# A change to a kernel

A Trainium2 kernel in raw Bass. Each change is traced through the code before it is run; then its result is given, and at the end why.

## The inputs

The reference program's inputs, by name, type and shape:

~~~text
x: float32 [2, 256, 512]
ctx_4096: float32 [2, 512, 512]
L0_attn_Wq: float32 [512, 4096]
L0_attn_bq: float32 [4096]
L0_attn_Wk: float32 [512, 4096]
L0_attn_bk: float32 [4096]
L0_attn_Wv: float32 [512, 4096]
L0_attn_bv: float32 [4096]
L0_attn_Wo: float32 [4096, 512]
L0_attn_bo: float32 [512]
L0_attn_gq: float32 [4096]
L0_attn_gk: float32 [4096]
L0_xattn_x1_scale: float32 [1]
L0_xattn_x1_zp: float32 [1]
L0_xattn_x2_scale: float32 [1]
L0_xattn_x2_zp: float32 [1]
L0_ffn_base_W: float32 [512, 512]
L0_ffn_base_b: float32 [512]
L0_ffn_router_W: float32 [15, 512]
L0_ffn_router_b: float32 [15]
L0_ffn_A: float32 [8, 16, 512]
L0_ffn_B: float32 [8, 512, 16]
L0_ffn_expert_map: int32 [15]
~~~

## The kernel

This version passes the check below. Parts that the changes do not touch are left out, as marked.

~~~python
from contextlib import ExitStack
import concourse.bass as bass
from concourse import mybir
F32 = mybir.dt.float32
F32R = mybir.dt.float32r
BF16 = mybir.dt.bfloat16
I32 = mybir.dt.int32
ALU = mybir.AluOpType
ACT = mybir.ActivationFunctionType
AX = mybir.AxisListType
P = 128
B, S, D = 2, 256, 512
T = B * S
NT = T // P
NC = D // P
SKV = 512
NH, DH = 32, 128
NP = NH // 2
NS = 2 * NH
PW = 2 * DH
INNER = NH * DH
NE, RK, NR = 8, 16, 15
RA = P + NR + 1
# ... lines 24 to 30 left out
def decoder_layer(nc, x, ctx_t, wk, wq, wv, wo, bk, bq, bv, bo, gk, gq, qscal, ra_w, base_b, router_b, bm_w,
                  expert_map, out):
    st = ExitStack()
    with st:
        def sem(name):
            return st.enter_context(nc.semaphore(name))
        def bank(name, shape, dt=F32):
# ... lines 38 to 48 left out
        def here(name, shape, dt, at=None):
            return place(name, shape, dt, at)[0]
        xnt_hi = here("xnt_hi", [P, NC, T], F32R)
        xnt_lo = here("xnt_lo", [P, NC, T], F32R)
        k_all, k_at = place("k_all", [P, NH, T], F32)
        q_all, q_at = place("q_all", [P, NH, T], F32)
# ... lines 55 to 62 left out
        o_hi = here("o_hi", [P, T], F32R)
        o_lo = here("o_lo", [P, T], F32R)
        wo_hi = here("wo_hi", [P, D], F32R)
        wo_lo = here("wo_lo", [P, D], F32R)
        raw, raw_at = place("raw", [P, 4, 512], F32)
        probs = here("probs", [P, 2, 2, S], F32, raw_at + 2 * 2048)
        w_hi = here("w_hi", [P, 2, NC * PW], F32R)
        w_lo = here("w_lo", [P, 2, NC * PW], F32R)
# ... lines 71 to 76 stand in the diff
        g_c = here("g_c", [P, NH], F32)
# ... lines 78 to 91 left out
        qc = here("qc", [P, 8], F32)
        assert top[0] <= nc.sbuf_usable_end, (top[0], nc.sbuf_usable_end)
        half = NT * PW * 4
# ... lines 95 to 100 left out
        KS = T * 4
        ctx_f = here("ctx_f", [P, B * NC, SKV], F32, q_at)
# ... lines 103 to 108 stand in the diff
        em_i = here("em_i", [P, NR], I32, k_at + 12 * KS + 64)
        bb_b = here("bb_b", [P, D], F32, k_at + 14 * KS)
        wo_30_hi = here("wo_30_hi", [P, D], F32R, k_at + 5 * KS)
        wo_30_lo = here("wo_30_lo", [P, D], F32R, k_at + 6 * KS)
        k_31_hi = here("k_31_hi", [P, T], F32R, k_at + 7 * KS)
# ... lines 114 to 126 stand in the diff
        emf = here("emf", [P, NR], F32, small_at)
# ... lines 128 to 140 left out
        rsd = here("rsd", [P, NT], F32, small_at + 5632)
# ... lines 142 to 146 left out
        wo_last_hi = here("wo_last_hi", [P, D], F32R, q_at + 22 * KS)
        wo_last_lo = here("wo_last_lo", [P, D], F32R, q_at + 23 * KS)
        wo_last_f = here("wo_last_f", [P, D], F32, k_at + 4 * KS)
        o_last_hi = here("o_last_hi", [P, T], F32R, q_at + 24 * KS)
        o_last_lo = here("o_last_lo", [P, T], F32R, q_at + 25 * KS)
        hwt_hi = here("hwt_hi", [P, NT, P], F32R, qh_at)
        hwt_lo = here("hwt_lo", [P, NT, P], F32R, ql_at)
        acc = [bank(f"acc{t}", [P, D]) for t in range(NT)]
        p_v = bank("p_v", [P, 2, PW])
        p_s = bank("p_s", [P, 2, S])
        p_t = bank("p_t", [P, 2, S])
# ... lines 158 to 167 stand in the diff
        ln_shift = sem("ln_shift")
# ... lines 169 to 173 left out
        w_hi_done = sem("w_hi_done")
        w_lo_dve = sem("w_lo_dve")
        w_lo_pool = sem("w_lo_pool")
# ... lines 177 to 192 left out
        exp_done = sem("exp_done")
# ... lines 194 to 197 left out
        pt_lo_done = sem("pt_lo_done")
        pv_done = sem("pv_done")
        o_hi_done = sem("o_hi_done")
        o_lo_done = sem("o_lo_done")
        v_ready = sem("v_ready")
        v_hi_done = sem("v_hi_done")
        v_lo_done = sem("v_lo_done")
# ... lines 205 to 208 left out
        ctx_back = sem("ctx_back")
# ... lines 210 to 214 left out
        map_landed = sem("map_landed")
# ... lines 216 to 221 stand in the diff
        wo_last_done = sem("wo_last_done")
# ... lines 223 to 230 stand in the diff
        linear_done = sem("linear_done")
        q1_done = sem("q1_done")
        q1t_ready = sem("q1t_ready")
# ... lines 234 to 242 stand in the diff
        base_b_added = sem("base_b_added")
# ... lines 244 to 257 left out
        hwt_lo_done = sem("hwt_lo_done")
# ... lines 259 to 267 stand in the diff
        def head(a, h):
# ... lines 269 to 277 left out
        def _(sp):
# ... lines 279 to 284 left out
            def load_heads(w, i, before):
                for r in range(4):
                    sp.wait_ge(w_lo_dve, before + 4 * i + r - 3)
                    sp.dma_start(raw[:, r, :], w[bass.ds(4 * i + r, 1)].rearrange("a p n -> (a p) n")
                                 ).then_inc(w_landed[r], 16)
            sp.dma_start(qs_b[:], qscal.partition_broadcast(P)).then_inc(qs_landed, 16)
            for i in range(1, NH // 4):
                load_heads(wk, i, 0)
                if i <= NT:
                    g = slice(2 * (i - 1), 2 * i)
                    sp.dma_start(ctx_f[:, g, :], ctx_t[:, g, :]).then_inc(ctx_landed[i - 1], 16)
                if i == NT:
                    sp.dma_start(bo_b[:], bo.partition_broadcast(P)).then_inc(x_bo_landed, 16)
                    for t in range(NT):
# ... lines 299 to 305 stand in the diff
                             ).then_inc(w_landed[n], 16)
            def load_wo(h):
                sp.dma_start(raw[:, 1, :], wo[bass.ds(h, 1)].rearrange("a p n -> (a p) n")
                             ).then_inc(w_landed[1], 16)
            for n in range(4):
                sp.wait_ge(w_lo_dve, U1 - 3 + n if n < 2 else U1 + n - 1)
# ... lines 312 to 330 left out
            sp.dma_start(ra_f[:], ra_w).then_inc(ra_landed, 16)
            sp.dma_start(bm_f[:], bm_w).then_inc(bm_landed, 16)
            sp.dma_start(bb_b[:], base_b.partition_broadcast(P)).then_inc(base_b_landed, 16)
            sp.dma_start(rb_b[:], router_b.partition_broadcast(P)).then_inc(router_b_landed, 16)
            sp.dma_start(em_i[:], expert_map.partition_broadcast(P)).then_inc(map_landed, 16)
            pair_loads(11)
# ... lines 337 to 342 stand in the diff
            for n, (t, cols, y) in enumerate(out_parts()):
# ... lines 344 to 384 stand in the diff
            pe.wait_ge(x3_normed, t + 1)
            for c in range(NC):
                mm = pe.transpose(acc[t][:, c * P:(c + 1) * P], xn[:, t, c * P:(c + 1) * P], ident[:])
            mm.then_inc(x3t_ready, 1)
        def low_rank(pe, t):
# ... lines 390 to 393 left out
            for c in range(NC):
                pe.matmul(acc[t][:, 0:2 * RA], xnt_hi[:, c, tt], ra_hl[:, c, :, :].rearrange("p g n -> p (g n)"),
                          start=(c == 0), stop=False, skip_group_check=True)
                mm = pe.matmul(acc[t][:, 0:RA], xnt_lo[:, c, tt], ra_hl[:, c, 0, :], start=False,
                               stop=(c == NC - 1), skip_group_check=True)
            mm.then_inc(low_rank_ready, 1)
        def base_out(pe, t, chunks=range(NC), halves=(0, 1)):
            tt = slice(t * P, (t + 1) * P)
            if t == 0 and chunks[0] == 0:
                pe.wait_ge(w_lo_pool, NS - 1)
            if t < 2:
                pe.wait_ge(x2_done, 3 + t)
# ... lines 406 to 412 stand in the diff
                for c in chunks:
                    hi, lo = [w[:, g, c * PW:(c + 1) * PW] for w in (w_hi, w_lo)]
# ... lines 415 to 418 left out
        def _(pe):
# ... lines 420 to 448 left out
            def project(i, r, before):
# ... lines 450 to 455 left out
                for c in range(NC):
                    pe.matmul(p_flat[2 + n], hi[:, c, :], xnt_hi[:, c, :], start=(c == 0), stop=False)
                    pe.matmul(p_flat[2 + n], lo[:, c, :], xnt_hi[:, c, :], start=False, stop=False)
                    mm = pe.matmul(p_flat[2 + n], hi[:, c, :], xnt_lo[:, c, :], start=False, stop=(c == NC - 1))
                mm.then_inc(proj_ready, 1)
            def sum_squares(sums, dst, n):
                pe.wait_ge(summed, n)
                for t in range(NT):
                    mm = pe.matmul(dst[:, t:t + 1], sums[:, t * P:(t + 1) * P], ones[:, 0:1],
                                   start=True, stop=True)
                mm.then_inc(ssq_ready, 1)
            first_unit()
            for r in range(1, 4):
                project(0, r, 0)
# ... lines 470 to 477 stand in the diff
            pe.wait_ge(diag_made, NT)
            pe.matmul(p_flat[1], ones[:], diag[:].rearrange("p t n -> p (t n)"), start=True, stop=True
# ... lines 480 to 483 left out
            def scores(h, b, s=None):
# ... lines 485 to 501 left out
            def transpose_probs(s, b):
                pe.wait_ge(p_normed, s + 1)
                for m in range(2):
                    for a in range(2):
                        mm = pe.transpose(p_t[:, m, a * P:(a + 1) * P],
                                          probs[:, b, a, m * P:(m + 1) * P], ident[:])
                mm.then_inc(pt_ready, 1)
# ... lines 509 to 523 left out
            def project_out(h, b):
                if b == 0:
                    pe.wait_ge(o_lo_done, h + 1)
                    pe.wait_ge(w_lo_pool, 2 * h + 2)
                for t in (2 * b, 2 * b + 1):
                    tt = slice(t * P, (t + 1) * P)
                    pe.matmul(acc[t][:], o_hi[:, tt], wo_hi[:], start=False, stop=False, skip_group_check=True)
                    pe.matmul(acc[t][:], o_lo[:, tt], wo_hi[:], start=False, stop=False, skip_group_check=True)
                    mm = pe.matmul(acc[t][:], o_hi[:, tt], wo_lo[:], start=False, stop=False,
# ... lines 533 to 559 stand in the diff
                mm.then_inc(pv_done, 1)
            def pair(p, par, first=False):
                for j in range(4):
# ... lines 563 to 571 left out
                    else:
                        v_tile(p + 1, j, 1 - par, w_lo_pool, 4 * p - 1)
                    if not (first and j < 2):
# ... lines 575 to 602 stand in the diff
            scores(0, 0)
            v_tile(0, 2, 0, w_lo_dve, U1 + 2)
# ... lines 605 to 610 left out
                pair(2 * i + 2, 0)
# ... lines 612 to 652 stand in the diff
                          ).then_inc(y_ready, 1)
        @block.scalar
        def _(act):
            def weights_hi(i, r, before, landed):
                u = before + 4 * i + r
                act.wait_ge(w_landed[r], 16 * (landed + i + 1))
                if not peeled(u, 0, 2):
                    act.wait_ge(proj_ready, u - 1)
                act.copy(w_hi[:, r % 2, 0:NC * DH], raw[:, r, :]).then_inc(w_hi_done, 1)
            def take(i, r, before, dst, bias):
# ... lines 663 to 671 left out
                else:
                    act.activation(head(dst, h), p_flat[2 + r % 2], ACT.Identity, bias=column(bias, h))
                    act.activation(square[:, r % 2, :], p_flat[2 + r % 2], ACT.Square, bias=column(bias, h)
# ... lines 675 to 680 stand in the diff
                               bias=x_bias[:, t:t + 1]).then_inc(ln_done_act, 1)
# ... lines 682 to 697 left out
            for r in range(4):
# ... lines 699 to 701 left out
                else:
                    if r == 2:
# ... lines 704 to 710 stand in the diff
            def pair_weights_hi(n, buf, half_, landed):
                act.wait_ge(w_landed[n], 16 * (NH // 2 + landed))
                act.copy(w_hi[:, buf, half_ * 512:(half_ + 1) * 512], raw[:, n, :]).then_inc(w_hi_done, 1)
            def split_k_hi(h):
                act.copy(k_hi[:], head(k_all, h)).then_inc(kq_hi, 1)
            def split_q_hi(h):
                act.copy(q_hi[:], head(q_all, h)).then_inc(kq_hi, 1)
            def v_half_hi(pair, e, par):
                act.wait_ge(v_ready, 2 * pair + e + 1)
                act.copy(v_hi[:, par, 2 * e:2 * e + 2, :], p_v[:]).then_inc(v_hi_done, 1)
            def exps(s, b, n):
                act.wait_ge(nb_done, s + 1)
                for a in range(2):
                    act.activation(probs[:, n, a, :], p_s[:, a, :], ACT.Exp, bias=nbias[:, n, a:a + 1],
                                   scale=rq_t[:, 2 * b + a:2 * b + a + 1], accum_out=rsum[:, n, a:a + 1]
                                   ).then_inc(exp_done, 1)
# ... lines 727 to 735 left out
            pair_weights_hi(0, 1, 0, 2)
            v_half_hi(0, 0, 0)
# ... lines 738 to 752 stand in the diff
                act.activation(o_hi[:], p_o[:], ACT.Identity, bias=column(bv_c, h - 1)).then_inc(o_hi_done, 1)
            def late_hi(n):
                if n == 0:
                    act.wait_ge(wo_last_landed, 16)
                    act.copy(wo_last_hi[:], wo_last_f[:]).then_inc(wo_last_hi_done, 1)
# ... lines 758 to 767 left out
            def probs_hi(s):
                act.wait_ge(pt_ready, s + 1)
                act.copy(pt_hi[:], p_t[:]).then_inc(pt_hi_done, 1)
            def pair(p, par):
                for j in range(4):
# ... lines 773 to 786 left out
                    if b == 1:
# ... lines 788 to 792 left out
                        act.copy(wo_hi[:], raw[:, 1, :]).then_inc(w_hi_done, 1)
                    else:
                        pair_weights_hi(0, par, j // 2, 3 + 2 * p + j // 2)
# ... lines 796 to 819 stand in the diff
                pair(2 * i + 1, 1)
# ... lines 821 to 824 left out
            def linear(t):
# ... lines 826 to 837 stand in the diff
                act.activation(xn[:, t, :], x_res[:, t, :], ACT.Identity, scale=rstd[:, t:t + 1],
                               bias=cb[:, t:t + 1]).then_inc(x3_normed, 1)
            def x3_hi(t):
# ... lines 841 to 861 stand in the diff
            normalise(3)
            x3_hi(2)
# ... lines 864 to 875 left out
        def _(pool):
# ... lines 877 to 910 left out
            def pair_chunk_lo(buf, half_, slot, n):
                cols = slice(half_ * 512, (half_ + 1) * 512)
                chunk_lo(w_lo[:, buf, cols], w_hi[:, buf, cols], slot, n)
# ... lines 914 to 927 left out
            def pair(p, par):
                for j in range(4):
# ... lines 930 to 935 left out
                    if peeled(p, NP - 5, NP - 4) and j == 0:
                        pool.memset(ones_b[:], 1.0).then_inc(ones_b_made, 1)
            def last_pair():
# ... lines 939 to 945 stand in the diff
                pair(2 * i + 2, 0)
# ... lines 947 to 957 stand in the diff
            pool.wait_ge(base_b_landed, 16)
            pool.wait_ge(x3_normed, NT)
            for t in range(NT):
                pool.tensor_tensor(x_res[:, t, :], x_res[:, t, :], bb_b[:], ALU.add).then_inc(base_b_added, 1)
        @block.vector
        def _(dve):
# ... lines 964 to 969 left out
            def later(ins):
                nonlocal links
                links += 1
                ins.then_inc(chain, 1)
                return links
            def done(n):
                dve.wait_ge(chain, n)
# ... lines 977 to 1011 left out
            def weights_lo(i, r, before):
                dve.wait_ge(w_hi_done, before + 4 * i + r + 1)
                n = r % 2
                dve.tensor_tensor(w_lo[:, n, 0:NC * DH], raw[:, r, :], w_hi[:, n, 0:NC * DH], ALU.subtract
                                  ).then_inc(w_lo_dve, 1)
# ... lines 1017 to 1043 left out
            def quantise_ctx(g, step):
                n = slice(2 * g, 2 * g + 2)
                c = ctx_f[:, n, :]
                if step == 0:
                    dve.wait_ge(ctx_landed[g], 16)
                    dve.tensor_scalar(c, c, qc[:, 1:2], qs_b[:, 3:4], ALU.mult, ALU.add).then_inc(ctx_step, 1)
                elif step == 1:
                    dve.wait_ge(ctx_step, 2 * g + 1)
                    dve.tensor_scalar(c, c, QMIN, QMAX, ALU.max, ALU.min).then_inc(ctx_step, 1)
                else:
# ... lines 1054 to 1059 stand in the diff
                dve.tensor_tensor(acc[t][:], xb[:, t, :], bo_b[:], ALU.add).then_inc(acc_seeded, 1)
            for i in range(1, NH // 4):
                for r in range(4):
                    weights_lo(i, r, 0)
                    n = 4 * (i - 1) + r - 3
                    if n < 0:
                        if r == 2:
# ... lines 1067 to 1079 stand in the diff
            dve.wait_ge(rms_done, 1)
            for t in range(NT):
                dve.tensor_scalar(diag[:, t, :], ident[:], rk_t[:, t:t + 1], None, ALU.mult).then_inc(diag_made, 1)
# ... lines 1083 to 1092 left out
            def slot_max(s, b, n):
                dve.wait_ge(scores_ready, s + 1)
                dve.tensor_reduce(nmax[:, n, :], p_s[:], AX.X, ALU.max, negate=True).then_inc(max_done, 1)
                dve.wait_ge(max_done, s + 1)
                dve.tensor_tensor(nbias[:, n, :], nmax[:, n, :], rq_t[:, 2 * b:2 * b + 2], ALU.mult
                                  ).then_inc(nb_done, 1)
            def slot_norm(s, n):
                dve.wait_ge(exp_done, 2 * s + 2)
                dve.reciprocal(rinv[:, n, :], rsum[:, n, :]).then_inc(rinv_done, 1)
                dve.wait_ge(rinv_done, s + 1)
                dve.tensor_scalar(probs[:, n, 0, :], probs[:, n, 0, :], rinv[:, n, 0:1], None, ALU.mult)
                dve.tensor_scalar(probs[:, n, 1, :], probs[:, n, 1, :], rinv[:, n, 1:2], None, ALU.mult
                                  ).then_inc(p_normed, 1)
            def v_half_lo(pair, e, par):
                dve.wait_ge(v_hi_done, 2 * pair + e + 1)
                dve.tensor_tensor(v_lo[:, par, 2 * e:2 * e + 2, :], p_v[:], v_hi[:, par, 2 * e:2 * e + 2, :],
                                  ALU.subtract).then_inc(v_lo_done, 1)
            def out_lo(h):
                dve.wait_ge(o_hi_done, h + 1)
                dve.scalar_tensor_tensor(out=o_lo[:], in0=p_o[:], scalar=column(bv_c, h), in1=o_hi[:],
                                         op0=ALU.add, op1=ALU.subtract).then_inc(o_lo_done, 1)
# ... lines 1114 to 1130 left out
            v_half_lo(0, 1, 0)
            def last_out_lo(n):
# ... lines 1133 to 1140 stand in the diff
                    dve.wait_ge(wo_last_hi_done, 1)
                    dve.tensor_tensor(wo_last_lo[:], wo_last_f[:], wo_last_hi[:], ALU.subtract
# ... lines 1143 to 1156 left out
            def probs_lo(s):
                dve.wait_ge(pt_hi_done, s + 1)
                dve.tensor_tensor(pt_lo[:], p_t[:], pt_hi[:], ALU.subtract).then_inc(pt_lo_done, 1)
# ... lines 1160 to 1189 left out
            def pair_coefficients(g):
                a = slice(2 * g, 2 * g + 2)
                dve.wait_ge(rstd_ready, g + 1)
                link(dve.tensor_scalar(cs[:, a], rstd[:, a], qc[:, 0:1], None, ALU.mult))
                link(dve.tensor_tensor(cm[:, a], mv[:, a, 0], cs[:, a], ALU.mult))
                dve.tensor_scalar(cb[:, a], cm[:, a], -1.0, qs_b[:, 1:2], ALU.mult, ALU.add).then_inc(coef_ready, 1)
# ... lines 1196 to 1214 stand in the diff
                return later(dve.bn_stats(stats[:, t, :], x_res[:, t, :]))
            def variance3(t, n):
                done(n)
                link(dve.bn_aggr(mv[:, t, :], stats[:, t, :]))
                dve.tensor_scalar(vare[:, t:t + 1], mv[:, t, 1:2], EPS_LN, None, ALU.add).then_inc(var_ready, 1)
            def bias3(t):
                dve.wait_ge(rstd_ready, 3 + t)
                dve.scalar_tensor_tensor(out=cb[:, t:t + 1], in0=mv[:, t, 0:1], scalar=-1.0,
                                         in1=rstd[:, t:t + 1], op0=ALU.mult, op1=ALU.mult).then_inc(coef_ready, 1)
            def x3_lo(t):
                dve.wait_ge(x3_hi_done, t + 1)
# ... lines 1226 to 1281 stand in the diff
                dve.wait_ge(low_rank_ready, t + 1)
# ... lines 1283 to 1373 left out
~~~

## The check

Each version is built for the chip and then run in the instruction-level simulator with its race detector on. The run must end, and the outputs must be finite and agree with the reference within bounds. A version can fail by a data race, a semaphore race, a deadlock, NaN or inf, wrong values, a read of memory that it has not written, or a refusal by the build. The simulator fills memory that was never written with NaN and refuses most reads of bytes that still belong to an earlier tile. The race detector takes semaphore waits and drains, with what follows from them, as order. Queue order serves between TensorE's matmuls and transposes, except in the row-tile case below; on another engine it does not order a compute instruction's write after an earlier compute instruction's read, whatever the distance. It also counts as data races, when nothing orders them, two engines on one PSUM bank and 32-partition quadrant, reads included; two matmuls from different row tiles of one tiling mode into one bank and quadrant; and two Pool instructions in which different Q7 cores both read or both write the same 16 partitions, the cores being counted from each operand's start partition. A wait on an engine's compute instruction covers its earlier compute instructions. Most reads of SBUF or PSUM bytes last written under another tensor's name are refused, padding included.

## Change 1, to the kernel above

~~~diff
--- before.py
+++ after.py
@@ -71,6 +71,7 @@
         ident = here("ident", [P, P], F32)
         ident_r = here("ident_r", [P, P], F32R)
         ones = here("ones", [P, P], F32)
+        ones_r = here("ones_r", [P, P], F32R)
         bk_c = here("bk_c", [P, NH], F32)
         bq_c = here("bq_c", [P, NH], F32)
         bv_c = here("bv_c", [P, NH], F32)
@@ -103,6 +104,10 @@
         ctx_k = here("ctx_k", [P, B * NC, SKV], BF16, q_at + 8 * KS)
         xb = here("xb", [P, NT, D], F32, q_at + 12 * KS)
         bo_b = here("bo_b", [P, D], F32, q_at + 20 * KS)
+        ctx_sum = here("ctx_sum", [P, B, SKV], F32R, q_at + 16 * KS)
+        ctx_part = here("ctx_part", [P, 2 * B, SKV], F32, q_at + 24 * KS)
+        corr_f = here("corr_f", [P, B, SKV], F32, q_at + 22 * KS)
+        corr_kept = nc.dram_tensor("corr_kept", (P, B, SKV), F32, kind="Internal").ap()
         ctx_kept = nc.dram_tensor("ctx_kept", (P, B * NC, SKV), BF16, kind="Internal").ap()
         x_res = here("x_res", [P, NT, D], F32, k_at)
         rb_b = here("rb_b", [P, NR], F32, k_at + 12 * KS)
@@ -114,13 +119,14 @@
         k_31_lo = here("k_31_lo", [P, T], F32R, k_at + 8 * KS)
         q_31_hi = here("q_31_hi", [P, T], F32R, k_at + 9 * KS)
         q_31_lo = here("q_31_lo", [P, T], F32R, k_at + 10 * KS)
+        o_30_hi = here("o_30_hi", [P, T], F32R, k_at + 11 * KS)
+        o_30_lo = here("o_30_lo", [P, T], F32R, k_at + 13 * KS)
         bm_f = here("bm_f", [P, D], F32, k_at + 15 * KS)
         ra_f = here("ra_f", [P, NC * RA], F32, k_at + 16 * KS)
         ctx_q = here("ctx_q", [P, B * NC, SKV], BF16, k_at + 18 * KS)
         xn = here("xn", [P, NT, D], F32, q_at)
         q1t = here("q1t", [P, NT, NC, P], BF16, q_at + 6 * KS)
-        corr_hi = here("corr_hi", [P, B, SKV], F32R, q_at + 8 * KS)
-        corr_lo = here("corr_lo", [P, B, SKV], F32R, q_at + 4 * KS)
+        corr = here("corr", [P, B, SKV], F32, q_at + 8 * KS)
         hw = here("hw", [P, NT, P], F32, q_at + 10 * KS)
         ones_b = here("ones_b", [P, P], BF16, q_at + 11 * KS)
         small_at = q_at + 12 * KS
@@ -158,10 +164,15 @@
         p_o = bank("p_o", [P, T])
         p_flat = [p_v[:].rearrange("p a b -> p (a b)"), p_s[:].rearrange("p a b -> p (a b)"),
                   p_t[:].rearrange("p a b -> p (a b)"), p_o[:]]
+        last_o_bank = [p_flat[3][:, 0:S], p_flat[0][:, 0:S]]
+        product_bank = [p_flat[3], p_flat[0], p_flat[3], p_flat[0]]
+        q1t_bank = [p_flat[1], p_flat[2], p_flat[1], p_flat[2]]
+        y_bank = [p_flat[3], p_flat[0], p_flat[1], p_flat[2]]
         x_landed = [sem(f"x_landed{t}") for t in range(NT)]
         const_landed = sem("const_landed")
         w_landed = [sem(f"w_landed{r}") for r in range(4)]
         consts_made = sem("consts_made")
+        ones_r_made = sem("ones_r_made")
         ln_rstd = sem("ln_rstd")
         ln_var = sem("ln_var")
         ln_done = sem("ln_done")
@@ -216,6 +227,12 @@
         wo_last_landed = sem("wo_last_landed")
         stored = sem("stored")
         ctx_step = sem("ctx_step")
+        sum_step = sem("sum_step")
+        ctx_summed = sem("ctx_summed")
+        col_sums_ready = sem("col_sums_ready")
+        corr_made = sem("corr_made")
+        corr_kept_out = sem("corr_kept_out")
+        corr_back = sem("corr_back")
         chain = sem("chain")
         acc_seeded = sem("acc_seeded")
         wo_last_hi_done = sem("wo_last_hi_done")
@@ -223,8 +240,6 @@
         x1_ready = sem("x1_ready")
         ones_b_made = sem("ones_b_made")
         ctx_quantised = sem("ctx_quantised")
-        col_sums_ready = sem("col_sums_ready")
-        col_part_done = sem("col_part_done")
         var_ready = sem("var_ready")
         rstd_ready = sem("rstd_ready")
         coef_ready = sem("coef_ready")
@@ -234,9 +249,6 @@
         q1t_out = sem("q1t_out")
         row_part_done = sem("row_part_done")
         product_ready = sem("product_ready")
-        col_lo_done = sem("col_lo_done")
-        col_part_added = sem("col_part_added")
-        x1_kept = sem("x1_kept")
         row_sums_ready = sem("row_sums_ready")
         x2_done = sem("x2_done")
         x3_normed = sem("x3_normed")
@@ -259,9 +271,9 @@
         y_ready = sem("y_ready")
         out_done = sem("out_done")
         def last_halves():
-            return [p_flat[NT - 1][:, 0:PW], acc[1][:, 0:PW]]
+            return [y_bank[NT - 1][:, 0:PW], acc[1][:, 0:PW]]
         def out_parts():
-            whole = [(t, slice(0, D), p_flat[t]) for t in range(NT - 1)]
+            whole = [(t, slice(0, D), y_bank[t]) for t in range(NT - 1)]
             return whole + [(NT - 1, slice(g * PW, (g + 1) * PW), half) for g, half in enumerate(last_halves())]
         def peeled(n, first, end):
             return isinstance(n, int) and first <= n < end
@@ -299,7 +311,11 @@
                         sp.dma_start(xb[:, t, :], x[t]).then_inc(x_bo_landed, 16)
             sp.wait_ge(ctx_quantised, B * NC // 2)
             sp.dma_start(ctx_kept, ctx_k[:]).then_inc(ctx_kept_out, 16)
-            with sp.Fori(0, NH // 4) as i:
+            load_heads(wq, 0, NH)
+            load_heads(wq, 1, NH)
+            sp.wait_ge(corr_made, B)
+            sp.dma_start(corr_kept, corr_f[:]).then_inc(corr_kept_out, 16)
+            with sp.Fori(2, NH // 4) as i:
                 load_heads(wq, i, NH)
             def load_wv(pair, c, n):
                 sp.dma_start(raw[:, n, :], wv[bass.ds(2 * pair + c, 1)].rearrange("a p n -> (a p) n")
@@ -337,6 +353,8 @@
             sp.wait_ge(scores_ready, 2 * 22)
             sp.wait_ge(ctx_kept_out, 16)
             sp.dma_start(ctx_q[:], ctx_kept).then_inc(ctx_back, 16)
+            sp.wait_ge(corr_kept_out, 16)
+            sp.dma_start(corr[:], corr_kept).then_inc(corr_back, 16)
             for p in range(12, NP - 1):
                 pair_loads(p)
             pair_loads(NP - 1)
@@ -344,41 +362,36 @@
                 sp.wait_ge(out_done, n + 1)
                 sp.dma_start(out[t][:, cols], xn[:, t, cols]).then_inc(stored, 16)
             sp.wait_ge(stored, 16 * (NT + 1))
-        def column_sums(pe, b):
-            if b == 0:
-                pe.wait_ge(ctx_back, 16)
-                pe.wait_ge(ones_b_made, 1)
+        def transpose_q1(pe, t):
+            if t == 0:
+                pe.wait_ge(exp_done, 2 * NS)
+            elif t == 1:
+                pe.wait_ge(pt_lo_done, NS)
+            else:
+                pe.wait_ge(q1t_out, t - 1)
+            pe.wait_ge(q1_done, t + 1)
             for c in range(NC):
-                mm = pe.matmul(p_flat[b], ones_b[:], ctx_q[:, b * NC + c, :], start=(c == 0), stop=(c == NC - 1))
-            mm.then_inc(col_sums_ready, 1)
-        def add_column_part(pe, t):
-            if t % 2 == 0:
-                pe.wait_ge(col_lo_done, t // 2 + 1)
-            pe.wait_ge(linear_done, t + 1)
-            pe.matmul(acc[t][:], ident_r[:], corr_hi[:, t // 2, :], start=False, stop=False, skip_group_check=True)
-            pe.matmul(acc[t][:], ident_r[:], corr_lo[:, t // 2, :], start=False, stop=True, skip_group_check=True
-                      ).then_inc(col_part_added, 1)
-        def transpose_q1(pe, t):
-            pe.wait_ge(q1_done, t + 1)
-            if t >= 2:
-                pe.wait_ge(q1t_out, t - 1)
-            for c in range(NC):
-                mm = pe.transpose(p_flat[2 + t % 2][:, c * P:(c + 1) * P], xn[:, t, c * P:(c + 1) * P], ident[:])
+                mm = pe.transpose(q1t_bank[t][:, c * P:(c + 1) * P], xn[:, t, c * P:(c + 1) * P], ident[:])
             mm.then_inc(q1t_ready, 1)
         def quant_product(pe, t):
+            if t == 0:
+                pe.wait_ge(ctx_back, 16)
+                pe.wait_ge(o_lo_done, NH + 1)
+            elif t == 1:
+                pe.wait_ge(o_lo_done, NH + 2)
+            else:
+                pe.wait_ge(x2_done, t - 1)
             pe.wait_ge(q1t_out, t + 1)
-            if t >= 2:
-                pe.wait_ge(x2_done, t - 1)
-            elif t == 1:
-                pe.wait_ge(col_lo_done, 2)
             for c in range(NC):
-                mm = pe.matmul(p_flat[t % 2], q1t[:, t, c, :], ctx_q[:, t // 2 * NC + c, :], start=(c == 0),
+                mm = pe.matmul(product_bank[t], q1t[:, t, c, :], ctx_q[:, t // 2 * NC + c, :], start=(c == 0),
                                stop=(c == NC - 1))
             mm.then_inc(product_ready, 1)
         def row_sums(pe):
+            pe.wait_ge(q1t_out, NT)
+            pe.wait_ge(ones_b_made, 1)
             for t in range(NT):
                 for c in range(NC):
-                    mm = pe.matmul(p_flat[3][:, t:t + 1], q1t[:, t, c, :], ones_b[:, 0:1],
+                    mm = pe.matmul(q1t_bank[3][:, t:t + 1], q1t[:, t, c, :], ones_b[:, 0:1],
                                    start=(c == 0), stop=(c == NC - 1))
             mm.then_inc(row_sums_ready, 1)
         def transpose_x3(pe, t):
@@ -406,7 +419,7 @@
             elif t == 3:
                 pe.wait_ge(row_part_done, 1)
             if t < NT - 1:
-                groups = [(p_flat[t].rearrange("p (g n) -> p g n", g=2), slice(0, 2))]
+                groups = [(y_bank[t].rearrange("p (g n) -> p g n", g=2), slice(0, 2))]
             else:
                 groups = [(last_halves()[g], slice(g, g + 1)) for g in halves]
             for dst, g in groups:
@@ -470,8 +483,13 @@
             with pe.Fori(1, NH // 4) as i:
                 for r in range(4):
                     project(i, r, 0)
+            pe.wait_ge(ones_r_made, 1)
+            for b in range(B):
+                pe.wait_ge(ctx_summed, b + 1)
+                pe.matmul(p_flat[b], ones_r[:], ctx_sum[:, b, :], start=True, stop=True).then_inc(col_sums_ready, 1)
             project(0, 0, NH)
             project(0, 1, NH)
+            pe.wait_ge(corr_made, B)
             sum_squares(acc_k, p_flat[0], NH)
             project(0, 2, NH)
             project(0, 3, NH)
@@ -533,27 +551,27 @@
                                    skip_group_check=True)
                 if b == 1:
                     mm.then_inc(wo_used, 1)
-            def project_last(n):
+            def project_last(n, tiles=range(2)):
                 w, b = n % 2, n // 2
                 pe.wait_ge(o_lo_done, NH - 1 + n)
                 if w == 0:
                     pe.wait_ge(w_lo_pool, NS - 3)
                 else:
                     pe.wait_ge(wo_last_done, 1)
-                oh, ol, wh, wl = ((o_hi, o_lo, wo_30_hi, wo_30_lo), (o_last_hi, o_last_lo, wo_last_hi, wo_last_lo))[w]
-                for t in (2 * b, 2 * b + 1):
+                oh, ol, wh, wl = ((o_30_hi, o_30_lo, wo_30_hi, wo_30_lo),
+                                  (o_last_hi, o_last_lo, wo_last_hi, wo_last_lo))[w]
+                for t in [2 * b + i for i in tiles]:
                     tt = slice(t * P, (t + 1) * P)
                     pe.matmul(acc[t][:], oh[:, tt], wh[:], start=False, stop=False, skip_group_check=True)
                     pe.matmul(acc[t][:], ol[:, tt], wh[:], start=False, stop=False, skip_group_check=True)
                     mm = pe.matmul(acc[t][:], oh[:, tt], wl[:], start=False, stop=(w == 1), skip_group_check=True)
                     if w == 1:
                         mm.then_inc(x1_ready, 1)
-            def probs_v(s, within, b, par, half):
+            def probs_v(s, within, b, par, dst):
                 pe.wait_ge(pt_lo_done, s + 1)
                 for m in range(2):
                     cols = slice(within * DH, (within + 1) * DH)
                     vh, vl = v_hi[:, par, 2 * b + m, cols], v_lo[:, par, 2 * b + m, cols]
-                    dst = p_o[:, half * S:(half + 1) * S]
                     pe.matmul(dst, vh, pt_hi[:, m, :], start=(m == 0), stop=False)
                     pe.matmul(dst, vl, pt_hi[:, m, :], start=False, stop=False)
                     mm = pe.matmul(dst, vh, pt_lo[:, m, :], start=False, stop=(m == 1))
@@ -575,28 +593,39 @@
                         project_out(h - 1, b)
                     if j == 0:
                         pe.wait_ge(v_lo_done, 2 * p + 2)
-                    probs_v(s, j // 2, b, par, b)
+                    probs_v(s, j // 2, b, par, p_o[:, b * S:(b + 1) * S])
+            def last_scores(s):
+                j = s - (NS - 4)
+                scores(NH - 2 + j % 2, j // 2, s)
+            def last_probs_v(s):
+                j = s - (NS - 4)
+                probs_v(s, j % 2, j // 2, 1, last_o_bank[j % 2])
             def last_pair():
-                for j in range(4):
-                    s = NS - 4 + j
-                    if j < 3:
-                        scores(NH - 2 + (j + 1) % 2, (j + 1) // 2, s + 1)
-                    transpose_probs(s, j % 2)
-                    if j == 0:
-                        v_tile(NP - 1, 3, 1, w_lo_pool, 0, range(NC - 1, NC))
-                    if j == 3:
-                        column_sums(pe, 0)
-                    if j < 2:
-                        project_out(NH - 3, j)
-                    if j > 0:
-                        project_last(j - 1)
-                    if j == 0:
-                        pe.wait_ge(v_lo_done, NH - 1)
-                    if j == 2:
-                        pe.wait_ge(v_lo_done, NH)
-                    probs_v(s, j % 2, j // 2, 1, j % 2)
-                column_sums(pe, 1)
-                project_last(3)
+                s = NS - 4
+                last_scores(s + 1)
+                transpose_probs(s, 0)
+                v_tile(NP - 1, 3, 1, w_lo_pool, 0, range(NC - 1, NC))
+                last_scores(s + 2)
+                pe.wait_ge(v_lo_done, NH - 1)
+                pe.wait_ge(o_lo_done, NH - 2)
+                last_probs_v(s)
+                transpose_probs(s + 1, 1)
+                project_out(NH - 3, 0)
+                pe.wait_ge(v_lo_done, NH)
+                last_probs_v(s + 1)
+                last_scores(s + 3)
+                transpose_probs(s + 2, 0)
+                project_last(0)
+                project_last(1)
+                last_probs_v(s + 2)
+                transpose_probs(s + 3, 1)
+                project_out(NH - 3, 1)
+                pe.wait_ge(o_lo_done, NH)
+                last_probs_v(s + 3)
+                project_last(2)
+                project_last(3, range(0, 1))
+                transpose_q1(pe, 0)
+                project_last(3, range(1, 2))
             v_tile(0, 0, 0, w_lo_dve, U1 + 2)
             v_tile(0, 1, 0, w_lo_dve, U1 + 2)
             sum_squares(acc_q, p_flat[2], U1)
@@ -612,41 +641,34 @@
             for p in range(NP - 5, NP - 1):
                 pair(p, p % 2)
             last_pair()
-            transpose_q1(pe, 0)
-            add_column_part(pe, 0)
-            add_column_part(pe, 1)
             quant_product(pe, 0)
             transpose_q1(pe, 1)
             quant_product(pe, 1)
-            add_column_part(pe, 2)
             transpose_q1(pe, 2)
-            add_column_part(pe, 3)
             transpose_q1(pe, 3)
+            transpose_x3(pe, 0)
             quant_product(pe, 2)
-            transpose_x3(pe, 0)
             quant_product(pe, 3)
+            low_rank(pe, 0)
+            transpose_x3(pe, 1)
+            base_out(pe, 0)
+            transpose_x3(pe, 2)
             row_sums(pe)
-            transpose_x3(pe, 1)
-            low_rank(pe, 0)
-            base_out(pe, 0, range(0, 2))
-            transpose_x3(pe, 2)
-            base_out(pe, 0, range(2, NC))
             transpose_x3(pe, 3)
             low_rank(pe, 1)
             low_rank(pe, 2)
             low_rank(pe, 3)
             base_out(pe, 1)
             base_out(pe, 2)
+            base_out(pe, 3, halves=(0,))
             pe.wait_ge(hw_done, 1)
             for t in range(NT):
                 mm = pe.transpose(acc[0][:, t * P:(t + 1) * P], hw[:, t, :], ident[:])
             mm.then_inc(hwt_ready, 1)
-            base_out(pe, 3, halves=(0,))
+            base_out(pe, 3, halves=(1,))
             pe.wait_ge(rab_lo_done, 2)
             pe.wait_ge(hwt_lo_done, 1)
             for n, (t, cols, y) in enumerate(out_parts()):
-                if n == NT:
-                    base_out(pe, 3, halves=(1,))
                 pe.matmul(y, hwt_hi[:, t, :], bm_hi[:, cols], start=False, stop=False, skip_group_check=True)
                 pe.matmul(y, hwt_lo[:, t, :], bm_hi[:, cols], start=False, stop=False, skip_group_check=True)
                 pe.matmul(y, hwt_hi[:, t, :], bm_lo[:, cols], start=False, stop=True, skip_group_check=True
@@ -675,6 +697,7 @@
                                    ).then_inc(squared, 1)
             act.wait_ge(consts_made, 1)
             act.copy(ident_r[:], ident[:])
+            act.copy(ones_r[:], ones[:]).then_inc(ones_r_made, 1)
             def normalise_x(t):
                 act.wait_ge(ln_shift, t // 2 + 1)
                 act.activation(xin[:, t, :], xin[:, t, :], ACT.Identity, scale=rstd[:, t:t + 1],
@@ -704,7 +727,12 @@
                         act.wait_ge(acc_seeded, NT)
                         act.wait_ge(ctx_kept_out, 16)
                     take(0, r - 2, NH, q_all, bq_c)
-            with act.Fori(1, NH // 4) as i:
+            with act.Fori(1, 3) as i:
+                for r in range(4):
+                    weights_hi(i, r, NH, NH // 4)
+                    take(i if r >= 2 else i - 1, (r - 2) % 4, NH, q_all, bq_c)
+            act.wait_ge(corr_kept_out, 16)
+            with act.Fori(3, NH // 4) as i:
                 for r in range(4):
                     weights_hi(i, r, NH, NH // 4)
                     take(i if r >= 2 else i - 1, (r - 2) % 4, NH, q_all, bq_c)
@@ -738,15 +766,11 @@
             pair_weights_hi(1, 1, 1, 2)
             exps(0, 0, 0)
             v_half_hi(0, 1, 0)
-            def column_part(b):
-                act.wait_ge(col_sums_ready, b + 1)
-                act.activation(corr_hi[:, b, :], p_flat[b], ACT.Copy, scale=qc[:, 3:4]
-                               ).then_inc(col_part_done, 1)
             def last_out_hi(n):
                 act.wait_ge(pv_done, NS - 3 + n)
                 cols = slice(n // 2 * S, (n // 2 + 1) * S)
                 h = NH - 2 + n % 2
-                act.activation((o_hi, o_last_hi)[n % 2][:, cols], p_o[:, n % 2 * S:(n % 2 + 1) * S], ACT.Identity,
+                act.activation((o_30_hi, o_last_hi)[n % 2][:, cols], last_o_bank[n % 2], ACT.Identity,
                                bias=bv_c[:, h:h + 1]).then_inc(o_hi_done, 1)
             def head_out_hi(h):
                 act.wait_ge(pv_done, 2 * h)
@@ -796,24 +820,23 @@
                     if b == 1 and peeled(s, 47, 56):
                         late_hi((s - 47) // 2)
             def last_pair():
-                p = NP - 1
-                for j in range(4):
-                    s = NS - 4 + j
-                    if j == 0:
-                        head_out_hi(NH - 2)
-                    else:
-                        last_out_hi(j - 1)
-                    probs_hi(s)
-                    if j < 3:
-                        exps(s + 1, (j + 1) // 2, (j + 1) % 2)
-                    if j == 0:
-                        act.wait_ge(w_landed[1], 16 * (NH // 2 + 3 + 2 * p))
-                        act.copy(wo_30_hi[:], raw[:, 1, :]).then_inc(w_hi_done, 1)
-                        v_half_hi(NP - 1, 1, 1)
-                        pair_weights_hi(0, 1, 0, 3 + 2 * p)
-                    elif j == 2:
-                        pair_weights_hi(0, 1, 1, 4 + 2 * p)
-                column_part(0)
+                s = NS - 4
+                landed = 3 + 2 * (NP - 1)
+                head_out_hi(NH - 2)
+                probs_hi(s)
+                exps(s + 1, 0, 1)
+                v_half_hi(NP - 1, 1, 1)
+                act.wait_ge(w_landed[1], 16 * (NH // 2 + landed))
+                act.copy(wo_30_hi[:], raw[:, 1, :]).then_inc(w_hi_done, 1)
+                last_out_hi(0)
+                probs_hi(s + 1)
+                exps(s + 2, 1, 0)
+                pair_weights_hi(0, 1, 0, landed)
+                last_out_hi(1)
+                probs_hi(s + 2)
+                exps(s + 3, 1, 1)
+                probs_hi(s + 3)
+                last_out_hi(2)
                 last_out_hi(3)
             pair(0, 0)
             with act.Fori(0, (NP - 6) // 2) as i:
@@ -826,12 +849,9 @@
                 act.wait_ge(coef_ready, t // 2 + 1)
                 act.activation(xn[:, t, :], acc[t][:], ACT.Relu, scale=cs[:, t:t + 1], bias=cb[:, t:t + 1]
                                ).then_inc(linear_done, 1)
-            def keep_x1(t):
-                act.wait_ge(col_part_added, t + 1)
-                act.copy(x_res[:, t, :], acc[t][:]).then_inc(x1_kept, 1)
             def q1_out(t):
                 act.wait_ge(q1t_ready, t + 1)
-                act.activation(q1t[:, t, :, :].rearrange("p c n -> p (c n)"), p_flat[2 + t % 2], ACT.Identity,
+                act.activation(q1t[:, t, :, :].rearrange("p c n -> p (c n)"), q1t_bank[t], ACT.Identity,
                                bias=qc[:, 7:8]).then_inc(q1t_out, 1)
             def normalise(t):
                 act.wait_ge(coef_ready, 3 + t)
@@ -841,21 +861,17 @@
                 act.wait_ge(x3t_ready, t + 1)
                 act.copy(xnt_hi[:, :, t * P:(t + 1) * P], acc[t][:].rearrange("p (c n) -> p c n", c=NC)
                          ).then_inc(x3_hi_done, 1)
-            column_part(1)
             linear(0)
             linear(1)
+            pair_weights_hi(0, 1, 1, 3 + 2 * (NP - 1) + 1)
             q1_out(0)
-            keep_x1(0)
-            keep_x1(1)
             q1_out(1)
             linear(2)
             linear(3)
-            keep_x1(2)
+            normalise(0)
             q1_out(2)
-            normalise(0)
+            x3_hi(0)
             q1_out(3)
-            x3_hi(0)
-            keep_x1(3)
             normalise(1)
             x3_hi(1)
             normalise(2)
@@ -939,7 +955,6 @@
                 n = 4 + 4 * (NP - 1)
                 chunk_lo(wo_30_lo[:], wo_30_hi[:], 1, n)
                 pair_chunk_lo(1, 0, 0, n + 1)
-                pair_chunk_lo(1, 1, 0, n + 2)
             pair(0, 0)
             with pool.Fori(0, (NP - 6) // 2) as i:
                 pair(2 * i + 1, 1)
@@ -947,11 +962,14 @@
             for p in range(NP - 5, NP - 1):
                 pair(p, p % 2)
             last_pair()
-            for g in range(2):
+            def pair_rstd(g):
                 pool.wait_ge(var_ready, g + 1)
                 pool.tensor_tensor(rstd[:, 2 * g:2 * g + 2], vare[:, 2 * g:2 * g + 2], mhalf[:, 0:2], ALU.pow
                                    ).then_inc(rstd_ready, 1)
+            pair_rstd(0)
             mark_experts()
+            pair_chunk_lo(1, 1, 0, 4 + 4 * (NP - 1) + 2)
+            pair_rstd(1)
             for t in range(NT):
                 pool.wait_ge(var_ready, 3 + t)
                 pool.tensor_tensor(rstd[:, t:t + 1], vare[:, t:t + 1], mhalf[:, 0:1], ALU.pow).then_inc(rstd_ready, 1)
@@ -1054,6 +1072,19 @@
                     dve.wait_ge(ctx_step, 2 * g + 2)
                     dve.tensor_scalar(ctx_k[:, n, :], c, ROUND, ROUND + MID, ALU.add, ALU.subtract
                                       ).then_inc(ctx_quantised, 1)
+            def sum_ctx(b, step):
+                if step < 2:
+                    dve.wait_ge(ctx_quantised, 2 * b + step + 1)
+                    n = b * NC + 2 * step
+                    dve.tensor_tensor(ctx_part[:, 2 * b + step, :], ctx_k[:, n, :], ctx_k[:, n + 1, :], ALU.add
+                                      ).then_inc(sum_step, 1)
+                else:
+                    dve.wait_ge(sum_step, 2 * b + 2)
+                    dve.tensor_tensor(ctx_sum[:, b, :], ctx_part[:, 2 * b, :], ctx_part[:, 2 * b + 1, :], ALU.add
+                                      ).then_inc(ctx_summed, 1)
+            def make_corr(b):
+                dve.wait_ge(col_sums_ready, b + 1)
+                dve.tensor_scalar(corr_f[:, b, :], p_flat[b], qc[:, 3:4], None, ALU.mult).then_inc(corr_made, 1)
             def seed_acc(t):
                 if t == 0:
                     dve.wait_ge(x_bo_landed, 16 * (NT + 1))
@@ -1067,13 +1098,18 @@
                             quant_constants()
                     elif n < 12:
                         quantise_ctx(n // 3, n % 3)
-                    elif n < 24 and n % 3 == 0:
-                        seed_acc(n // 3 - 4)
+                    elif n < 18:
+                        sum_ctx((n - 12) // 3, n % 3)
+                    elif n < 22:
+                        seed_acc(n - 18)
             def mean_squares(src, n):
                 dve.wait_ge(ssq_ready, n)
                 dve.tensor_scalar(ssq[:], src[:, 0:NT], 1.0 / INNER, EPS_RMS, ALU.mult, ALU.add
                                   ).then_inc(ssq_out, 1)
-            for r in range(3):
+            weights_lo(0, 0, NH)
+            make_corr(0)
+            make_corr(1)
+            for r in range(1, 3):
                 weights_lo(0, r, NH)
             mean_squares(p_flat[0], 1)
             weights_lo(0, 3, NH)
@@ -1133,8 +1169,8 @@
                 dve.wait_ge(o_hi_done, NH - 1 + n)
                 cols = slice(n // 2 * S, (n // 2 + 1) * S)
                 h = NH - 2 + n % 2
-                dve.scalar_tensor_tensor(out=(o_lo, o_last_lo)[n % 2][:, cols], in0=p_o[:, n % 2 * S:(n % 2 + 1) * S],
-                                         scalar=bv_c[:, h:h + 1], in1=(o_hi, o_last_hi)[n % 2][:, cols],
+                dve.scalar_tensor_tensor(out=(o_30_lo, o_last_lo)[n % 2][:, cols], in0=last_o_bank[n % 2],
+                                         scalar=bv_c[:, h:h + 1], in1=(o_30_hi, o_last_hi)[n % 2][:, cols],
                                          op0=ALU.add, op1=ALU.subtract).then_inc(o_lo_done, 1)
             def late_lo(n):
                 if n == 0:
@@ -1196,19 +1232,19 @@
             def quantise(t):
                 dve.wait_ge(linear_done, t + 1)
                 dve.tensor_scalar(xn[:, t, :], xn[:, t, :], QMAX, ROUND, ALU.min, ALU.add).then_inc(q1_done, 1)
-            def second_sum(t):
-                dve.wait_ge(x1_kept, t + 1)
+            def add_correction(t):
+                if t == 0:
+                    dve.wait_ge(corr_back, 16)
+                dve.wait_ge(linear_done, t + 1)
+                return later(dve.tensor_tensor(x_res[:, t, :], acc[t][:], corr[:, t // 2, :], ALU.add))
+            def second_sum(t, n):
+                done(n)
                 dve.wait_ge(product_ready, t + 1)
-                dve.scalar_tensor_tensor(out=x_res[:, t, :], in0=p_flat[t % 2], scalar=qc[:, 2:3],
+                dve.scalar_tensor_tensor(out=x_res[:, t, :], in0=product_bank[t], scalar=qc[:, 2:3],
                                          in1=x_res[:, t, :], op0=ALU.mult, op1=ALU.add).then_inc(x2_done, 1)
-            def column_lo(b):
-                dve.wait_ge(col_part_done, b + 1)
-                dve.scalar_tensor_tensor(out=corr_lo[:, b, :], in0=p_flat[b], scalar=qc[:, 3:4],
-                                         in1=corr_hi[:, b, :], op0=ALU.mult, op1=ALU.subtract
-                                         ).then_inc(col_lo_done, 1)
             def row_part():
                 dve.wait_ge(row_sums_ready, 1)
-                dve.tensor_scalar(rsd[:], p_flat[3][:, 0:NT], qc[:, 5:6], qc[:, 6:7], ALU.mult, ALU.add
+                dve.tensor_scalar(rsd[:], q1t_bank[3][:, 0:NT], qc[:, 5:6], qc[:, 6:7], ALU.mult, ALU.add
                                   ).then_inc(row_part_done, 1)
             def stats3(t):
                 dve.wait_ge(x2_done, t + 1)
@@ -1226,56 +1262,58 @@
                 tt = slice(t * P, (t + 1) * P)
                 dve.tensor_tensor(xnt_lo[:, :, tt], acc[t][:].rearrange("p (c n) -> p c n", c=NC),
                                   xnt_hi[:, :, tt], ALU.subtract).then_inc(x3_lo_done, 1)
-            out_lo(NH - 3)
             slot_max(NS - 3, 0, 1)
             probs_lo(NS - 4)
+            out_lo(NH - 3)
             slot_norm(NS - 3, 1)
+            slot_max(NS - 2, 1, 0)
+            v_half_lo(NP - 1, 1, 1)
+            probs_lo(NS - 3)
             last_out_lo(0)
-            slot_max(NS - 2, 1, 0)
-            probs_lo(NS - 3)
             slot_norm(NS - 2, 0)
-            v_half_lo(NP - 1, 1, 1)
+            slot_max(NS - 1, 1, 1)
             last_out_lo(1)
-            slot_max(NS - 1, 1, 1)
             probs_lo(NS - 2)
+            slot_norm(NS - 1, 1)
             stats1(0)
-            slot_norm(NS - 1, 1)
-            last_out_lo(2)
-            probs_lo(NS - 1)
             n = stats1(1)
             pair_variance(0, n)
-            column_lo(0)
+            probs_lo(NS - 1)
+            last_out_lo(2)
+            pair_coefficients(0)
             last_out_lo(3)
-            pair_coefficients(0)
-            column_lo(1)
             quantise(0)
+            c0 = add_correction(0)
             stats1(2)
+            quantise(1)
             n = stats1(3)
             pair_variance(1, n)
-            quantise(1)
-            second_sum(0)
+            c1 = add_correction(1)
+            second_sum(0, c0)
+            n0 = stats3(0)
             pair_coefficients(1)
-            n0 = stats3(0)
             variance3(0, n0)
+            second_sum(1, c1)
             quantise(2)
-            second_sum(1)
             bias3(0)
+            n1 = stats3(1)
             quantise(3)
-            n1 = stats3(1)
             variance3(1, n1)
-            second_sum(2)
+            c2 = add_correction(2)
+            c3 = add_correction(3)
             bias3(1)
+            x3_lo(0)
+            second_sum(2, c2)
             n2 = stats3(2)
+            second_sum(3, c3)
             variance3(2, n2)
-            x3_lo(0)
-            second_sum(3)
-            bias3(2)
             n3 = stats3(3)
             variance3(3, n3)
+            bias3(2)
             x3_lo(1)
             bias3(3)
+            x3_lo(2)
             row_part()
-            x3_lo(2)
             x3_lo(3)
             dve.wait_ge(router_b_landed, 16)
             def logits(t):
~~~

### Trace

1. Hunks, in order.
- SBUF: `ones_r`; `ctx_sum` (q_at+16·KS), `ctx_part` (+24), `corr_f` (+22), DRAM `corr_kept`; `o_30_hi/lo` (k_at+11, +13); `corr` (q_at+8) replaces `corr_hi/lo`.
- Bank lists `last_o_bank`, `product_bank`, `q1t_bank`, `y_bank`; seven semaphores added or moved, four removed.
- SP: wq groups 0 and 1 peeled; `corr_f` stored; `corr` reloaded.
- PE: `column_sums` and `add_column_part` removed; waits of `transpose_q1`, `quant_product`, `row_sums` changed; column sums after the K loop; `last_pair` and tail reordered.
- ACT: `ones_r` copy; Q loop split at 3; `last_pair` and tail reordered.
- Pool: one `pair_chunk_lo` moved.
- DVE: `sum_ctx`, `make_corr`, `add_correction`; tail reordered.

2. Layout, KS = 2048 bytes. `ctx_k` (8·512·2 bytes) is slots 8–11. `xb` (4·512·4) would be slots 12–15, `ctx_sum` 16–17, `bo_b` 20, `corr_f` 22–23, `ctx_part` 24–27. No overlap among them. All alias heads of `q_all`. The first Q `take` follows `acc_seeded` ≥ NT; DVE issues `sum_ctx` (n = 12..17) before `seed_acc` (n = 18..21), so that wait covers the `ctx_part` accesses. `act.wait_ge(corr_kept_out, 16)` stands before group 3, and `Fori(1, 3)` writes heads up to 9. Heads 16, 17, 22, 23 come later; corr_kept_out follows corr_made, which follows col_sums_ready, so PE's read of `ctx_sum` is covered too.

3. Could these waits lock? `seed_acc(3)` is n = 21, i = 7, r = 0, inside the loop (maximum n = 24). `make_corr` needs col_sums_ready, which PE raises after the K loop, needing ones_r_made and ctx_summed. `weights_lo(0,0,NH)` before it needs ACT's first wq copy, loaded by SP after `ctx_quantised`. SP's `load_heads(wq,1,NH)` waits on w_lo_dve ≤ 36, reached from group 0. The chain is acyclic.

4. Column sums write `p_flat[0]`, `p_flat[1]`; `project` uses 2 and 3. `pe.wait_ge(corr_made, B)` precedes `sum_squares` into `p_flat[0]`, and the later `diag` matmul into `p_flat[1]`. Any earlier use of banks 0 and 1 is left out, as is `first_unit`. `ones_r` and `ctx_sum` are both F32R, each written under that name by ACT and DVE; integer sums of four quantised values are small.

5. `corr` reload at q_at+8..9 follows `scores_ready` ≥ 44, past heads 8 and 9. `o_30_hi` at k_at+11 and `o_30_lo` at +13 avoid `rb_b`/`em_i` (12) and `bb_b` (14). `add_correction(0)` waits on corr_back.

6. Last pair, s = 60. PE order: scores 61, T60, v_tile, scores 62, PV60, T61, project_out(29,0), PV61, scores 63, T62, last(0), last(1), PV62, T63, project_out(29,1), PV63. The waits inside `scores` are left out. Does scores 62 before PV60 lock? It needs exps(61), which ACT issues after `probs_hi(60)` and `head_out_hi(30)`; that waits pv_done ≥ 60, met by PV59. DVE: `slot_max(61)`, `probs_lo(60)`, `out_lo(29)`, `slot_norm(61)`, `slot_max(62)`, `v_half_lo(15,1,1)`. All inputs exist by then.

7. Bank `p_o` (`last_o_bank[0]`). o_lo_done is 30 after `out_lo(29)`, then 31..34 after `last_out_lo(0..3)`. PV60 waits ≥ 30: head 29 is read out. PV62 rewrites the bank after `project_last(0)` waited ≥ 31, covering ACT through o_hi_done. Bank `p_v`: PV61 waits `v_lo_done` ≥ 32, the last V read. PV63 waits o_lo_done ≥ 32. Both banks are closed.

8. Bank `p_t`. T61 overwrites what `probs_lo(60)` read: PV60 waited pt_lo_done ≥ 61 earlier on PE. T62 follows PV61 (≥ 62), T63 follows PV62 (≥ 63). `pt_hi`: `probs_hi(61)` waits pt_ready 62 from T61, a PE instruction after PV60, covering PV60's reads; `probs_lo(60)`'s read follows from PV60's wait. The same holds for 62 and 63.

9. `probs` buffers. exps(61) writes n=1, last read by T59: ACT's `probs_hi(60)` waited on T60. exps(62) writes n=0, after `probs_hi(61)`. exps(63) writes n=1 after `probs_hi(62)`. `nbias[:,0]` by `slot_max(62)` follows `slot_norm(61)`'s exp_done ≥ 124. `rsum[:,0]` by exps(62) follows nb_done 63, raised by DVE after its reciprocal 60. `p_s`: ACT and DVE are separated by nb_done and, for the next scores, by unseen waits.

10. Accumulation order. `project_out(29,1)` adds to acc[2], acc[3] before `project_last(2)` and `(3)`; acc[0..1] finish at `project_last(1)`, x1_ready 1, 2. `project_last(3)` split gives 3, 4. `o_hi` keeps head 29 until `project_out(29,1)` because head 30 now lands in `o_30_hi`.

11. Weights. `pair_weights_hi(0,1,0,landed)` writes `w_hi[:,1]` after `v_half_hi(15,1,1)` waited v_ready 32. The moved second half reads `raw[:,0]` with landed 34, as before (4+2·15). w_hi_done order is unchanged: wo_30, half 0, half 1. Pool's moved chunk waits for ACT after `linear(1)`, which needs coef_ready 1, hence `pair_rstd(0)`, issued earlier on Pool. The slot reload depends on the previous Pool chunk, also earlier. `project_last(0)` needs w_lo_pool ≥ 61, the wo_30 chunk. The wait inside `mark_experts` is left out.

12. `transpose_q1`. t=0 writes `p_s` after exp_done ≥ 128; `slot_max(63)` precedes through nb_done. t=1 writes `p_t` after pt_lo_done ≥ 64. t=2,3 wait q1t_out 1, 2. Does T(q1,0) between the halves of `project_last(3)` lock? `quantise(0)` follows `last_out_lo(3)`, `stats1(2)` comes after it; ACT does `last_out_hi(3)` then `linear(0)`. No cycle. `quant_product(0)` waits o_lo_done ≥ 33 for `p_o`, (1) ≥ 34 for `p_v`, (2),(3) x2_done 1, 2.

13. acc[t]: `add_correction(t)` waits linear_done t+1, so ACT's read precedes. `transpose_x3(t)` waits x3_normed, which follows `bias3(t)`, `second_sum(t)`, `done(n)`. `xn[:,t]` overwritten by `normalise(t)`: coef_ready 3+t follows product t, q1t_out, q1t_ready. `x_res` aliases k heads 0–3, long read. `wo_last_f` is slot 4.

14. Tail lock test. PE `transpose_x3(0)` needs `normalise(0)`, after `linear(3)` and `bias3(0)`; DVE reaches `bias3(0)` needing product 1, linear 2 and Pool's rstd_ready 3. `transpose_q1(3)` needs `quantise(3)`, after `bias3(0)`. `x3_lo(0)` precedes `second_sum(2)`; PE issues x3t 0 before product 2. `low_rank(0)` needs `x3_lo(0)`. Pool: var_ready 2 is `pair_variance(1)`, 3 is `variance3(0)`; order kept. `rstd[0]` rewritten after `pair_coefficients(0)`, earlier on DVE than `variance3(0)`.

15. `y_bank`. `base_out(0)` writes `p_o` with x2_done ≥ 3: `second_sum(2)` read it. `base_out(1)` writes `p_v` with ≥ 4. t=2 writes `p_s`, last read by `q1_out(2)`; `row_sums` waited q1t_out 4. `row_sums` writes `p_t` after `q1_out(3)`; `base_out(3)` waits row_part_done. `base_out(0)` needs `second_sum(2)`, which needs product 2, issued earlier on PE. `row_part` follows `x3_lo(2)`; PE issues x3t 2, then `row_sums`. acc[1] half 1 is now written after the hw transposes, which wait hw_done; that plausibly follows all logits, but those lines are left out, as is the final reader of `y`, which the diff leaves unchanged and which may take banks from `out_parts()`.

16. Values. `corr` = column sum · qc[3], added in fp32 to acc, the same as the removed hi+lo matmuls; the residual lacks nothing else.

17. No printed line yields a fault. The riskiest new access is PV61/PV63 into `p_v`, closed by `pe.wait_ge(v_lo_done, NH)` and `pe.wait_ge(o_lo_done, NH)`; next is `base_out(3)` half 1 into acc[1] behind `hw_done`. The remaining risk is a race in unseen waits. The forecast is a pass.

Verdict before the run: it passes the check (chance of passing: 66 in 100).

### Result

The version passed the check. It also gave the right result on a Trainium2 chip.

## Why change 1 passed

A near version failed with a data race:

~~~text
PsumBankConflict: PSUM bank conflict (core 0): Activation READ(acc0) and the earlier DVE READ(acc0) both use PSUM bank 0, partitions 0-31, and nothing orders them: the earlier instruction is DVE instruction #627 and engine Activation is only synchronized with DVE instructions through #626.
Prior Instruction I-4493 : DVE TensorTensor wait:S[x1_ready]>=1 out=[dt.float32@x_res_105_set:[[2048, 128], [1, 512]]] in=[dt.float32@acc0_set:[[512, 128], [1, 512]], dt.float32@corr_122_set:[[1024, 128], [1, 512]]] op=AluOpType.add  update:S[chain]++1
[cut]
~~~

From that version to this one (the hunks that bear on the fault; 10 others are left out):

~~~diff
--- before.py
+++ after.py
@@ -1238,5 +1236,5 @@
                 if t == 0:
                     dve.wait_ge(corr_back, 16)
-                dve.wait_ge(x1_ready, t + 1)
+                dve.wait_ge(linear_done, t + 1)
                 return later(dve.tensor_tensor(x_res[:, t, :], acc[t][:], corr[:, t // 2, :], ALU.add))
             def second_sum(t, n):
@@ -1284,12 +1282,12 @@
             last_out_lo(2)
             pair_coefficients(0)
-            c0 = add_correction(0)
             last_out_lo(3)
             quantise(0)
-            c1 = add_correction(1)
+            c0 = add_correction(0)
+            stats1(2)
             quantise(1)
-            stats1(2)
             n = stats1(3)
             pair_variance(1, n)
+            c1 = add_correction(1)
             second_sum(0, c0)
             n0 = stats3(0)
~~~

The fragile place is the new `add_correction(t)`. Its DVE `tensor_tensor(x_res[:, t, :], acc[t][:], corr[:, t // 2, :], ALU.add)` reads the PSUM bank that ScalarE reads in `linear(t)`. Both only read, but the check counts two engines on one bank and quadrant as a race, reads included. The Trainium skill, "PSUM — Partial Sum Buffer", agrees: a ScalarE read and a VectorE read of one bank and quadrant raise `PSUM_COLLISION` and can return wrong data.

The line that keeps it right is `dve.wait_ge(linear_done, t + 1)`. `linear(t)` raises that semaphore on its activation, so the DVE read starts after ScalarE's read completes.

The near version had `dve.wait_ge(x1_ready, t + 1)`, which orders the add only after TensorE's last write, and issued `c0 = add_correction(0)` straight after `pair_coefficients(0)`. The message names this add (I-4493, `wait:S[x1_ready]>=1`, inputs acc0 and corr) as DVE instruction #627, with Activation synchronized through #626. That fits the `coef_ready` increment ending `pair_coefficients(0)`, so the Activation read is likely `linear(0)`, released at the same moment.

Here `quantise(t)` precedes each `add_correction(t)` and waits on the same value, so DVE has two waits on it; removing only one is not run. ScalarE's later `x3_hi(t)` follows the add through `done(n)`, `bias3(t)`, `normalise(t)` and `transpose_x3`. This version was also right on a chip.

The trace in hindsight. Step 13 decided it: "`add_correction(t)` waits linear_done t+1, so ACT's read precedes", the pair the near version left unordered. Step 17 ranked `p_v` and acc[1] as riskiest and omitted this access.

Step 2's "`Fori(1, 3)` writes heads up to 9" holds on a recount: i=2, r=3 takes head 4·2+1.

Steps 4, 6, 9, 11 and 15 rested on left-out lines: `first_unit`, the waits in `scores` and `mark_experts`, `hw_done` and the reader of `y`. The pass settles those doubts for the checker, including half 1 of `base_out(3)` into acc[1].

To carry over. When a change adds a VectorE read of a PSUM accumulator that ScalarE also reads, a wait on the TensorE producer is not enough: check that something orders one reader after the other, such as a wait on the other's completion semaphore, on a later compute instruction of its engine, or a chain of waits.
